# A change to a kernel

A Trainium2 kernel in raw Bass. Each change is traced through the code before it is run; then its result is given, and at the end why.

## The inputs

From the reference program:

~~~python
kernel_name = 'mk_decoder_preln_d1_seqx_r8_916a0b'
~~~

The reference program's inputs, by name, type and shape:

~~~text
x: float32 [4, 256, 256]
ctx_512: float32 [4, 256, 64]
L0_attn_W_in: float32 [4640, 256]
L0_attn_conv_w: float32 [4352, 4]
L0_attn_conv_b: float32 [4352]
L0_attn_D: float32 [32]
L0_attn_z_bias: float32 [256]
L0_attn_W_out: float32 [256, 256]
L0_xattn_W: float32 [1, 128]
L0_xattn_b: float32 [1]
L0_ffn_Wr: float32 [256, 7]
L0_ffn_br: float32 [7]
L0_ffn_gate_bias: float32 [7]
L0_ffn_Wup: float32 [7, 256, 256]
L0_ffn_bup: float32 [7, 256]
L0_ffn_Wgate: float32 [7, 256, 256]
L0_ffn_bgate: float32 [7, 256]
L0_ffn_Wdown: float32 [7, 256, 256]
L0_ffn_bdown: float32 [7, 256]
L0_ffn_Wsu: float32 [256, 256]
L0_ffn_bsu: float32 [256]
L0_ffn_Wsg: float32 [256, 256]
L0_ffn_bsg: float32 [256]
L0_ffn_Wsd: float32 [256, 256]
L0_ffn_bsd: float32 [256]
~~~

## The kernel

This version passes the check below. Parts that the changes do not touch are left out, as marked.

~~~python
from contextlib import ExitStack
import concourse.bass as bass
from concourse import mybir
P = 128
F32 = mybir.dt.float32
F32R = mybir.dt.float32r
I32 = mybir.dt.int32
BF16 = mybir.dt.bfloat16
ALU = mybir.AluOpType
ACT = mybir.ActivationFunctionType
AX = mybir.AxisListType
NSEQ, SEQ, DM = 4, 256, 256
T = NSEQ * SEQ // P
HALF = 512
KD = DM // P
NH, HD, NS = 32, 8, 64
PAIRS = NH // 2
TAPS = 4
C_X, C_B = 0, DM
C_C = C_B + NH * NS
C_Z = C_C + NH * NS
C_A = C_Z + DM
ZA = DM + NH
NE = 8
# ... lines 25 to 28 left out
P_SEM = 0.6
NEG = -1e30
CTX = 64
def decoder_layer(nc, x, ctx_in, W_in, conv_w, conv_b, D, z_bias, W_out, xw, xb, Wr, br, gate_bias,
# ... lines 33 to 37 left out
    with ExitStack() as stack:
        def sb(name, shape, dt=F32):
            return stack.enter_context(nc.sbuf_tensor(name, shape, dt))
        def sem(name):
            return stack.enter_context(nc.semaphore(name))
        bank = [stack.enter_context(nc.psum_tensor(f"bank{i}", [P, HALF], F32)) for i in range(8)]
        ident = sb("ident", [P, P])
        ident_bf = sb("ident_bf", [P, P], BF16)
        neg_tri = sb("neg_tri", [P, P])
        neg_ones = sb("neg_ones", [P, P])
# ... lines 48 to 60 stand in the diff
        xtok = sb("xtok", [P, T, DM])
        xsd = sb("xsd", [P, NSEQ, DM])
        y = sb("y", [P, T, DM])
        z = sb("z", [P, T, DM])
        sig = sb("sig", [P, T, DM])
        a_log = sb("a_log", [P, T, NH])
        neg_abs = sb("neg_abs", [P, T, NH])
        dts = sb("dts", [P, NH, T])
# ... lines 69 to 73 left out
        w_raw = [sb(f"w_raw{i}", [P, 2, DM]) for i in range(2)]
        parts = sb("parts", [P, 8, HALF], F32R)
        wth = [parts[:, i, :].rearrange("p (a k c) -> p a k c", a=2, k=KD) for i in range(2)]
        wtl = [parts[:, 2 + i, :].rearrange("p (a k c) -> p a k c", a=2, k=KD) for i in range(2)]
# ... lines 78 to 82 left out
        dec = [sb(f"dec{i}", [P, HALF]) for i in range(2)]
        g = [sb(f"g{i}", [P, HALF]) for i in range(2)]
# ... lines 85 to 89 left out
        wzh = sb("wzh", [P, KD, ZA], F32R)
        wzl = sb("wzl", [P, KD, ZA], F32R)
        zb = sb("zb", [P, DM])
        db = sb("db", [P, NH])
        woT = sb("woT", [P, KD, DM])
        yzT = [sb(f"yzT{i}", [P, DM]) for i in range(2)]
# ... lines 96 to 98 left out
        si = sb("si", [P, T])
        ew_raw = [sb(f"ew_raw{i}", [P, 3, KD * DM]) for i in range(2)]
        ewh = [sb(f"ewh{i}", [P, 3, KD, DM], F32R) for i in range(2)]
        ewl = [sb(f"ewl{i}", [P, 3, KD, DM], F32R) for i in range(2)]
        uh = sb("uh", [P, 4, HALF], F32R)
        ul = sb("ul", [P, 4, HALF], F32R)
        eh = parts[:, 0:4, :]
        el = parts[:, 4:8, :]
        b_rows = sb("b_rows", [2 * NE, DM])
        b_cols = sb("b_cols", [P, NE, 2, KD])
        eb = [sb(f"eb{i}", [P, 2, KD]) for i in range(2)]
        bd = sb("bd", [NE, DM])
        wr_raw = sb("wr_raw", [P, KD, 8])
        wrh = sb("wrh", [P, KD, 8], F32R)
        wrl = sb("wrl", [P, KD, 8], F32R)
# ... lines 114 to 120 left out
        prob = sb("prob", [P, T, NE])
        probT = sb("probT", [NE, T * P])
        lgT = probT
        u32 = conv[0][:].rearrange("p a (b n) -> p (a b) n", n=HALF)
        e32 = conv[1][:].rearrange("p a (b n) -> p (a b) n", n=HALF)
        xn = y
        wz_rawz = ew_raw[0][:, 0, :].rearrange("p (a d) -> p a d", a=2)
        wz_rawa = ew_raw[0][0:NH, 1, 0:DM]
# ... lines 129 to 143 left out
        norm_done, xn_done, xn2_done = sem("norm_done"), sem("xn_done"), sem("xn2_done")
        ut_turned, uth_done, utl_done = sem("ut_turned"), sem("uth_done"), sem("utl_done")
# ... lines 146 to 151 left out
        x_turned, x_read, y_init, z_ready = sem("x_turned"), sem("x_read"), sem("y_init"), sem("z_ready")
        misc_turned, misc_read, wj_done = sem("misc_turned"), sem("misc_read"), sem("wj_done")
        ctx_turned, ctx_read = sem("ctx_turned"), sem("ctx_read")
        pair_done, pair_read = sem("pair_done"), sem("pair_read")
        proj_done, acc_first, tap_done = sem("proj_done"), sem("acc_first"), sem("tap_done")
        expo_done, exp_done, cb_done = sem("expo_done"), sem("exp_done"), sem("cb_done")
        g_done, y_done = sem("g_done"), sem("y_done")
        b_turned, b_read, st_done, st_read = sem("b_turned"), sem("b_read"), sem("st_done"), sem("st_read")
# ... lines 160 to 167 stand in the diff
        prob_done, prob_turned, prob_read = sem("prob_done"), sem("prob_turned"), sem("prob_read")
        bdn_done, bdn_read = sem("bdn_done"), sem("bdn_read")
        ewh_done, ewl_done = sem("ewh_done"), sem("ewl_done")
        up_done, up_read, uh_done, ul_done = sem("up_done"), sem("up_read"), sem("uh_done"), sem("ul_done")
        gate2_done, silu2_done, e_done = sem("gate2_done"), sem("silu2_done"), sem("e_done")
        eh_done, el_done, down_done, acc_done = sem("eh_done"), sem("el_done"), sem("down_done"), sem("acc_done")
        def at_least(eng, s, n):
            if not isinstance(n, int) or n > 0:
                eng.wait_ge(s, n)
        def over_pairs(eng, body):
            body(1, 0, 1)
            with eng.Fori(1, PAIRS // 2 - 1) as k:
                body(2 * k, k, 0)
                body(2 * k + 1, k, 1)
            for n in range(PAIRS - 2, PAIRS + 1):
                body(n, n // 2, n % 2)
        def last(n, ahead):
            return isinstance(n, int) and n + ahead > PAIRS
        def over_experts(eng, body):
            for e in range(2):
                body(e, e // 2, e % 2)
            with eng.Fori(1, NE // 2 - 1) as k:
                body(2 * k, k, 0)
                body(2 * k + 1, k, 1)
            for e in range(NE - 2, NE):
# ... lines 193 to 195 left out
        def _(sp):
            def rows(w, m):
                if isinstance(m, int) and m == 0:
# ... lines 199 to 217 left out
            for i in range(2):
                sp.dma_start(xres[:, 4 * i:4 * i + 4, :], x_v[:, 4 * i:4 * i + 4, :]).then_inc(x_in[i], 16)
            load_w(0, 0)
            sp.dma_start(wz_rawz, W_in[C_Z:C_Z + DM, :].rearrange("(a p) d -> p a d", p=P)).then_inc(wz_in, 16)
# ... lines 222 to 233 left out
            for dst, src in ((b_rows[0:NR, :], bup), (b_rows[NR:NE, :], bsu.unsqueeze(0)),
                             (b_rows[NE:NE + NR, :], bgate), (b_rows[NE + NR:2 * NE, :], bsg.unsqueeze(0)),
                             (bd[0:NR, :], bdown), (bd[NR:NE, :], bsd.unsqueeze(0)),
# ... lines 237 to 254 left out
            def load_expert(e, q):
                at_least(sp, ewl_done, 3 * (e - 1))
                for j, w in enumerate((Wup, Wgate, Wdown)):
                    sp.dma_start(ew_raw[q][:, j, :].rearrange("p (k d) -> p k d", k=KD),
# ... lines 259 to 265 left out
            at_least(sp, ewl_done, 3 * (NE - 2))
            for j, w in enumerate((Wsu, Wsg, Wsd)):
                sp.dma_start(ew_raw[1][:, j, :].rearrange("p (k d) -> p k d", k=KD),
                             w.rearrange("(k p) d -> p k d", p=P)).then_inc(ew_in[1], 16)
            for i in range(4):
                sp.wait_ge(acc_done, T * (NE - 1) + 2 * i + 2)
                sp.dma_start(out_v[:, 2 * i:2 * i + 2, :], xres[:, 2 * i:2 * i + 2, :]).then_inc(y_out, 16)
            sp.wait_ge(y_out, 64)
        @block.gpsimd
        def _(pool):
            steps = [0]
            def link(ins):
                steps[0] += 1
                ins.then_inc(const_chain, 1)
                pool.wait_ge(const_chain, steps[0])
# ... lines 281 to 310 left out
            for b in range(NSEQ):
                ins = pool.tensor_tensor(by_head(xsd[:, b, :]), by_head(xtok[:, 2 * b, :]),
                                         sdec[:, b, :].unsqueeze(2).to_broadcast([P, NH, HD]), ALU.mult)
            link(ins)
            prepare(1, 1)
            pool.wait_ge(small_in, 12 * 16)
            for t in range(T):
                ins = pool.tensor_tensor(by_head(y[:, t, :]), by_head(xtok[:, t, :]),
                                         db[:].unsqueeze(2).to_broadcast([P, NH, HD]), ALU.mult)
            ins.then_inc(y_init, 1)
            pool.wait_ge(za_read, 2 * T)
            pool.tensor_tensor(z[:], z[:], zb[:].unsqueeze(1).to_broadcast([P, T, DM]), ALU.add).then_inc(z_ready, 1)
            def body(n, k, q):
# ... lines 324 to 340 stand in the diff
                pool.tensor_copy(eb[q][:], b_cols[:, bass.ds(e, 1), :, :].rearrange("p e a k -> p (e a) k")).then_inc(eb_done, 1)
                for v in range(4):
# ... lines 343 to 350 stand in the diff
                                       ALU.subtract).then_inc(el_done, 1)
            over_experts(pool, expert)
        @block.scalar
        def _(act):
            steps = [0]
            def link(ins):
                steps[0] += 1
                ins.then_inc(act_chain, 1)
                act.wait_ge(act_chain, steps[0])
            def split_turned(i, b):
                h, k = i % 4 // 2, i % 2
                act.wait_ge(ut_turned, i + 1)
                act.copy(uth[:, k, HALF * h:HALF * (h + 1)], bank[b][:]).then_inc(uth_done, 1)
            def split_w(m, q):
                act.wait_ge(w_turned, m + 1)
                at_least(act, proj_done, 4 * (m - 1))
                act.copy(parts[:, q, :], bank[6][:]).then_inc(wth_done, 1)
            def first_tap(m, k, q, u):
                act.wait_ge(proj_done, 4 * m + u + 1)
                if u == 0:
                    act.wait_ge(taps_in[q], 48 * (k + 1))
# ... lines 372 to 382 stand in the diff
                act.copy(a_log[:, t, :], b[:, DM:ZA]).then_inc(za_read, 1)
                act.copy(z[:, t, :], b[:, 0:DM]).then_inc(za_read, 1)
            split_w(0, 0)
# ... lines 386 to 392 stand in the diff
            first_tap(0, 0, 0, 0)
            first_tap(0, 0, 0, 1)
            for t in range(4):
                evacuate_za(t)
            first_tap(0, 0, 0, 2)
            for t in range(4, 8):
                evacuate_za(t)
            act.wait_ge(nabs_done, 1)
            link(act.activation(neg_abs[:], neg_abs[:], ACT.Exp))
            first_tap(0, 0, 0, 3)
            act.activation(neg_abs[:], neg_abs[:], ACT.Ln, bias=1.0).then_inc(sp_done, 1)
            for i in range(2):
                act.wait_ge(ctx_turned, i + 1)
                act.copy(ctxT[:, HALF * i:HALF * (i + 1)], bank[(4, 7)[i]][0:CTX, :]).then_inc(ctx_read, 1)
            first_tap(1, 0, 1, 0)
            for i in range(2):
                act.wait_ge(x_turned, i + 1)
                act.copy(xtok[:, 2 * i:2 * i + 2, :].rearrange("p t d -> p (t d)"), bank[2 + i % 2][:]).then_inc(x_read, 1)
            act.wait_ge(misc_turned, 1)
            act.copy(b_cols[:].rearrange("p e a k -> p k a e"),
                     bank[6][:, 0:KD * 2 * NE].rearrange("p (k a e) -> p k a e", k=KD, a=2)).then_inc(misc_read, 1)
            first_tap(1, 0, 1, 1)
            for i in range(2, 4):
                act.wait_ge(x_turned, i + 1)
                act.copy(xtok[:, 2 * i:2 * i + 2, :].rearrange("p t d -> p (t d)"), bank[2 + i % 2][:]).then_inc(x_read, 1)
# ... lines 418 to 421 left out
            first_tap(1, 0, 1, 3)
            for i in range(2):
                act.wait_ge(pair_done, i + 1)
                act.copy(sig[:].rearrange("p (b c) d -> p b c d", c=2)[:, 2 * i:2 * i + 2, 0, :],
                         bank[2 + i][:].rearrange("p (b d) -> p b d", b=2)).then_inc(pair_read, 1)
            act.wait_ge(pair_done, 3)
            act.activation(si[:], bank[6][:, 0:T], ACT.Identity, bias=xbb[:, 0:1]).then_inc(pair_read, 1)
# ... lines 429 to 434 stand in the diff
                    act.wait_ge(expo_done, a + 1)
                    at_least(act, g_done, a - 1)
                    act.activation(dec[b][:], bank[4 + b][:], ACT.Exp).then_inc(exp_done, 1)
                    if not last(n, 1):
                        if u == 0:
                            at_least(act, inter_done, n - 1)
                        first_tap(n + 1, k + (q + 1) // 2, 1 - q, u)
                    if u == 0:
                        act.wait_ge(b_turned, n)
                        at_least(act, st_done, n - 1)
                        act.copy(btok[:].rearrange("p b k -> p (b k)"), bank[6][:]).then_inc(b_read, 1)
                    if u == 1:
                        act.wait_ge(st_done, n)
                        at_least(act, inter_done, n - 1)
                        s_v = bank[6][:, 0:NSEQ * 2 * HD].rearrange("p (b j d) -> p b j d", b=NSEQ, j=2)
                        for j in range(2):
                            r = slice(NS * j, NS * (j + 1))
# ... lines 452 to 466 stand in the diff
            over_pairs(act, body)
            act.wait_ge(ew_in[0], 48)
            split_expert(0, 0)
            for t in range(T):
# ... lines 471 to 487 stand in the diff
                                   bias=eb[q][:, 0, v % 2:v % 2 + 1]).then_inc(up_read, 1)
                    if first:
                        act.wait_ge(up_read, v + 1)
                        act.copy(uh[:, v, :], u32[:, v, :]).then_inc(uh_done, 1)
                if first:
                    act.wait_ge(pexp_in, 1)
                    act.activation(lg[:], lg[:], ACT.Exp).then_inc(pexp_done, 1)
                if not (isinstance(e, int) and e == NE - 1):
# ... lines 496 to 498 left out
                def round_e(v):
                    act.wait_ge(e_done, 4 * e + v + 1)
                    at_least(act, down_done, 4 * e)
                    act.copy(eh[:, v, :], e32[:, v, :]).then_inc(eh_done, 1)
                for v in range(4):
                    act.wait_ge(gate2_done, 4 * e + v + 1)
                    at_least(act, el_done, 4 * (e - 1) + v + 1)
                    act.activation(e32[:, v, :], bank[v][:], ACT.Silu,
# ... lines 507 to 513 stand in the diff
                round_e(3)
            over_experts(act, expert)
        @block.vector
        def _(dve):
            steps = [0]
            def link(ins):
# ... lines 520 to 533 stand in the diff
                for _ in range(3):
                    link(dve.scalar_tensor_tensor(out=nt0[:, s], in0=rstd[:, s], scalar=-0.5, in1=rstd[:, s],
                                                  op0=ALU.mult, op1=ALU.mult))
# ... lines 537 to 547 stand in the diff
                s = slice(HALF * h, HALF * (h + 1))
                dve.wait_ge(uth_done, i + 1)
                dve.tensor_tensor(utl[:, k, s], bank[b][:], f32(uth[:, k, s]), ALU.subtract).then_inc(utl_done, 1)
            def rest_w(m, q):
                dve.wait_ge(wth_done, m + 1)
                dve.tensor_tensor(parts[:, 2 + q, :], bank[6][:],
                                  f32(parts[:, q, :]), ALU.subtract).then_inc(wtl_done, 1)
            def other_taps(m, q, u):
                j, h = u // 2, u % 2
                src = bank[u % 2][:].rearrange("p (b l) -> p b l", b=2)
                dst = conv[q][:, j, HALF * h:HALF * (h + 1)].rearrange("p (b l) -> p b l", b=2)
                dve.wait_ge(acc_first, 4 * m + u + 1)
                for d in range(1, TAPS):
                    if d > 1:
                        dve.wait_ge(tap_done, 3 * (4 * m + u) + d - 1)
                    dve.scalar_tensor_tensor(
                        out=dst[:, :, d:SEQ], in0=src[:, :, 0:SEQ - d], scalar=taps[q][:, j, TAPS - 1 - d:TAPS - d],
                        in1=dst[:, :, d:SEQ], op0=ALU.mult, op1=ALU.add).then_inc(tap_done, 1)
# ... lines 566 to 573 stand in the diff
            for k in range(KD):
                dve.wait_ge(wzh_done, k + 1)
                dve.tensor_tensor(wzl[:, k, :], bank[4 + k][:, 0:ZA], f32(wzh[:, k, :]), ALU.subtract).then_inc(wzl_done, 1)
            rest_turned(2, 2)
            rest_turned(3, 3)
            other_taps(0, 0, 0)
            rest_w(1, 1)
            other_taps(0, 0, 1)
            other_taps(0, 0, 2)
            dve.wait_ge(za_read, 2 * T)
            dve.scalar_tensor_tensor(out=neg_abs[:], in0=a_log[:], scalar=-1.0, in1=a_log[:],
                                     op0=ALU.mult, op1=ALU.min).then_inc(nabs_done, 1)
            other_taps(0, 0, 3)
            dve.wait_ge(sp_done, 1)
            dve.scalar_tensor_tensor(out=dts[:].rearrange("p h t -> p t h"), in0=a_log[:], scalar=0.0, in1=neg_abs[:],
                                     op0=ALU.max, op1=ALU.add).then_inc(dt_done, 1)
# ... lines 590 to 598 left out
            dve.tensor_copy(cpartsT[:, 2, :, :], cumT[:]).then_inc(cpart_done, 1)
            other_taps(1, 1, 1)
            dve.wait_ge(cum_done, 1)
            link(dve.tensor_copy(cum[:], bank[7][:, 0:T * NH].rearrange("p (h t) -> p h t", t=T)))
            tot = bank[7][:, T * NH:2 * T * NH].rearrange("p (h b c) -> p b c h", c=2, h=NH)
            dve.tensor_tensor(sdec[:], tot[:, :, 0, :], cum[:].rearrange("p h (b c) -> p b c h", c=2)[:, :, 0, :],
                              ALU.subtract).then_inc(cum_read, 1)
            other_taps(1, 1, 2)
# ... lines 607 to 614 stand in the diff
                                  ecum[:, :, bass.ds(2 * (n - 1), 2)].unsqueeze(3).to_broadcast([P, NSEQ, 2, HD]),
                                  ALU.mult).then_inc(y_step, 1)
                c0 = 2 * HD * (n - 1)
                dst = y[:, :, bass.ds(c0, 2 * HD)]
                dve.tensor_tensor(dst, bank[7][:, 0:2 * T * HD].rearrange("p (t d) -> p t d", t=T), dst,
                                  ALU.add).then_inc(y_step, 1)
                odd = y[:].rearrange("p (b c) d -> p b c d", c=2)[:, :, 1, bass.ds(c0, 2 * HD)]
                dve.wait_ge(y_step, 3 * (n - 1) + 2)
                dve.tensor_tensor(odd, odd, yint[:].rearrange("p b j d -> p b (j d)"), ALU.add).then_inc(y_step, 1)
            def body(n, k, q):
                for u in range(4):
                    a, b = 4 * (n - 1) + u, u % 2
                    dve.wait_ge(exp_done, a + 1)
                    dve.wait_ge(cb_done, a + 1)
                    at_least(dve, y_done, a - 1)
                    dve.tensor_tensor(g[b][:], bank[2 + b][:], dec[b][:], ALU.mult).then_inc(g_done, 1)
                    if not last(n, 1):
                        other_taps(n + 1, 1 - q, u)
                    if u == 0 and not (isinstance(n, int) and n == 1):
                        read_y(n - 1)
# ... lines 635 to 640 stand in the diff
                    link(dve.tensor_copy(wrh[:, :, 0:NR], wr_raw[:, :, 0:NR]))
                    dve.tensor_tensor(wrl[:, :, 0:NR], wr_raw[:, :, 0:NR], f32(wrh[:, :, 0:NR]),
                                      ALU.subtract).then_inc(wr_done, 1)
            def rest_expert(e, q):
                for j in range(3):
                    dve.wait_ge(ewh_done, 3 * e + j + 1)
                    dve.tensor_tensor(ewl[q][:, j, :, :].rearrange("p k d -> p (k d)"), ew_raw[q][:, j, :],
                                      f32(ewh[q][:, j, :, :].rearrange("p k d -> p (k d)")), ALU.subtract).then_inc(ewl_done, 1)
            over_pairs(dve, body)
# ... lines 650 to 676 stand in the diff
                link(dve.tensor_tensor(lg[:], bank[6][:, 0:T * 8].rearrange("p (t e) -> p t e", t=T)[:, :, 0:NR],
                                       brb[:, 0:1, :].to_broadcast([P, T, NR]), ALU.add))
                link(dve.tensor_tensor(bg[:], lg[:], brb[:, 1:2, :].to_broadcast([P, T, NR]), ALU.add))
                me = bg[:].unsqueeze(3).to_broadcast([P, T, NR, NR])
                other = bg[:].unsqueeze(2).to_broadcast([P, T, NR, NR])
                dve.tensor_tensor(gt[:], other, me, ALU.is_gt)
                link(dve.tensor_tensor(ge[:], other, me, ALU.is_ge))
                link(dve.tensor_tensor(ge[:].rearrange("p t a b -> p t (a b)"), ge[:].rearrange("p t a b -> p t (a b)"),
                                       earlier[:].rearrange("p a b -> p (a b)").unsqueeze(1).to_broadcast([P, T, NR * NR]),
                                       ALU.mult))
                link(dve.tensor_tensor(gt[:], gt[:], ge[:], ALU.max))
                link(dve.tensor_reduce(sel[:], gt[:], AX.X, ALU.add))
                link(dve.tensor_scalar(sel[:], sel[:], TOPK - 0.5, None, ALU.is_lt))
                link(dve.tensor_scalar(bg[:], sel[:], -NEG, NEG, ALU.mult, ALU.add))
                link(dve.tensor_tensor(lg[:], lg[:], sel[:], ALU.mult))
                link(dve.tensor_tensor(lg[:], lg[:], bg[:], ALU.add))
# ... lines 693 to 695 left out
                link(dve.tensor_reduce(mx[:], lg[:], AX.X, ALU.add))
                link(dve.reciprocal(mx[:], mx[:]))
                dve.tensor_tensor(prob[:, :, 0:NR], lg[:], mx[:].unsqueeze(2).to_broadcast([P, T, NR]),
                                  ALU.mult).then_inc(prob_done, 1)
            def accumulate(e):
                for t in range(T):
                    dve.wait_ge(down_done, 4 * e + t // 2 + 1)
                    dve.scalar_tensor_tensor(out=xres[:, t, :], in0=bank[4 + t // 2][:, DM * (t % 2):DM * (t % 2 + 1)],
                                             scalar=prob[:, t, bass.ds(e, 1)], in1=xres[:, t, :],
                                             op0=ALU.mult, op1=ALU.add).then_inc(acc_done, 1)
            def expert(e, k, q):
                first, second, final = (isinstance(e, int) and e == i for i in (0, 1, NE - 1))
                for v in range(4 * (not first)):
                    dve.wait_ge(up_read, 4 * e + v + 1)
# ... lines 710 to 722 stand in the diff
                    accumulate(e - 1)
                if not final:
                    rest_expert(e + 1, 1 - q)
                for v in range(4):
                    dve.wait_ge(silu2_done, 4 * e + v + 1)
                    dve.tensor_tensor(e32[:, v, :], e32[:, v, :], u32[:, v, :], ALU.mult).then_inc(e_done, 1)
            over_experts(dve, expert)
            dve.wait_ge(acc_done, T * (NE - 1))
            accumulate(NE - 1)
        @block.tensor
        def _(pe):
            def three(dst, passes, n):
                for k in range(n):
                    for i, (left, right) in enumerate(passes(k)):
                        ins = pe.matmul(dst, left, right, start=(k == 0 and i == 0), stop=(k == n - 1 and i == 2))
                return ins
            def turn_w(m, k, q, waits):
                pe.wait_ge(w_in[q], 16 * (k + 1))
                waits()
                for j in range(2):
                    for d in range(KD):
# ... lines 744 to 746 left out
            def project(m, q, u):
                j, h = u // 2, u % 2
                s = slice(HALF * h, HALF * (h + 1))
                if u == 0:
                    pe.wait_ge(wtl_done, m + 1)
                if isinstance(m, int) and m == 0 and u < 2:
                    pe.wait_ge(utl_done, 2 * u + 2)
                at_least(pe, tap_done, 3 * (4 * m + u - 1))
                three(bank[u % 2][:], lambda k: [(wth[q][:, j, k, :], uth[:, k, s]), (wth[q][:, j, k, :], utl[:, k, s]),
# ... lines 756 to 762 stand in the diff
            pe.wait_ge(const_done, 1)
            turn_w(0, 0, 0, lambda: None)
            pe.wait_ge(wz_in, 32)
            for k in range(KD):
                for j in range(2):
                    pe.transpose(bank[4 + k][:, j * P:(j + 1) * P], wz_rawz[:, j, k * P:(k + 1) * P], ident[:])
                pe.transpose(bank[4 + k][:, DM:ZA], wz_rawa[:, k * P:(k + 1) * P], ident[0:NH, 0:NH]).then_inc(wz_turned, 1)
            for i in range(4):
                turn_tokens(i, i)
            turn_w(1, 0, 1, lambda: pe.wait_ge(wtl_done, 1))
            def project_za(t):
                if t == 0:
                    pe.wait_ge(wzl_done, KD)
                    pe.wait_ge(utl_done, 4)
                at_least(pe, za_read, 2 * (t - 3))
                s = slice(t * P, (t + 1) * P)
                three(bank[2 + t % 4][:, 0:ZA], lambda k: [(uth[:, k, s], wzh[:, k, :]), (uth[:, k, s], wzl[:, k, :]),
                                                           (utl[:, k, s], wzh[:, k, :])], KD).then_inc(za_done, 1)
# ... lines 781 to 790 left out
            for k in range(KD):
                ins = pe.transpose(bank[6][:, k * 2 * NE:(k + 1) * 2 * NE], b_rows[:, k * P:(k + 1) * P], ident[0:2 * NE, 0:2 * NE])
# ... lines 793 to 795 left out
            for k in range(KD):
# ... lines 797 to 833 left out
            for i in range(2):
                pe.matmul(bank[2 + i][:], wj_rep[:], ctxT[:, HALF * i:HALF * (i + 1)], start=True, stop=True).then_inc(pair_done, 1)
# ... lines 836 to 839 left out
            turn_w(2, 1, 0, lambda: pe.wait_ge(pair_read, 3))
# ... lines 841 to 856 left out
            def body(n, k, q):
                for u in range(4):
# ... lines 859 to 869 left out
                    r = slice(NS * j, NS * (j + 1))
                    for i in range(4):
                        s = slice((4 * h + i) * P, (4 * h + i + 1) * P)
# ... lines 873 to 877 left out
                    if u == 0:
                        if not (isinstance(n, int) and n == 1):
                            weigh(n - 1, 1 - q, 3)
                        pe.wait_ge(wtl_done, min(n + 2, PAIRS + 1) if isinstance(n, int) else n + 2)
# ... lines 882 to 904 left out
            weigh(PAIRS, 0, 3)
            def turn_yz(t):
                pe.wait_ge(yz_done, t + 1)
                at_least(pe, yz_read, t - 2)
                for k in range(KD):
# ... lines 910 to 913 left out
            for t in range(T):
                o = bank[t // 2][:, DM * (t % 2):DM * (t % 2 + 1)]
                pe.matmul(o, ident[:], xres[:, t, :], start=True, stop=False)
                pe.wait_ge(yz_read, t + 1)
                for k in range(KD):
                    ins = pe.matmul(o, yzT[t % 2][:, k * P:(k + 1) * P], woT[:, k, :], start=False, stop=(k == KD - 1))
                if t % 2:
# ... lines 921 to 928 stand in the diff
                    n, m = v // 2, v % 2
                    s = slice(HALF * n, HALF * (n + 1))
                    c = slice(P * m, P * (m + 1))
                    at_least(pe, silu2_done, 4 * (e - 1) + v + 1)
                    if isinstance(e, int) and e == 0 and m == 0:
                        pe.wait_ge(utl_done, 6 + 2 * n)
                    three(bank[v][:], lambda k: [(ewh[q][:, 0, k, c], uth[:, k, s]), (ewh[q][:, 0, k, c], utl[:, k, s]),
                                                 (ewl[q][:, 0, k, c], uth[:, k, s])], KD).then_inc(up_done, 1)
            def gate(e, q, tiles=range(4)):
                for v in tiles:
                    n, m = v // 2, v % 2
                    c = slice(P * m, P * (m + 1))
# ... lines 941 to 943 left out
                    three(bank[v][:], lambda k: [(ewh[q][:, 1, k, c], uh[:, 2 * n + k, :]),
                                                 (ewh[q][:, 1, k, c], ul[:, 2 * n + k, :]),
                                                 (ewl[q][:, 1, k, c], uh[:, 2 * n + k, :])], KD).then_inc(gate2_done, 1)
            def down(e, q):
                for t in range(T):
                    n = t // 4
                    if t % 4 == 0:
# ... lines 951 to 957 stand in the diff
                                lambda k: [(eh[:, 2 * n + k, s], ewh[q][:, 2, k, :]), (eh[:, 2 * n + k, s], ewl[q][:, 2, k, :]),
# ... lines 959 to 971 stand in the diff
                    ins = pe.transpose(bank[6][:, t * 8:(t + 1) * 8], lgT[:, t * P:(t + 1) * P], ident[0:NE, 0:NE])
                ins.then_inc(gate_done, 1)
            def turn_prob():
                pe.wait_ge(prob_done, 1)
                for i in range(2):
                    for t in range(4):
                        ins = pe.transpose(bank[4 + i][0:NE, t * P:(t + 1) * P], prob[:, 4 * i + t, :], ident[:])
                    ins.then_inc(prob_turned, 1)
            def down_biases():
                pe.wait_ge(prob_read, 2)
                for i in range(4):
                    for t in range(2):
                        tt = 2 * i + t
                        ins = pe.matmul(bank[4 + i][:, DM * t:DM * (t + 1)], probT[:, tt * P:(tt + 1) * P], bd[:],
                                        start=True, stop=True)
# ... lines 987 to 994 stand in the diff
                    turn_prob()
                    gate(0, 0, range(2, 4))
                    down_biases()
                else:
                    up(e, q)
                    down(e - 1, 1 - q)
                    gate(e, q)
            over_experts(pe, expert)
            down(NE - 1, 1)
# ... lines 1004 to 1007 left out
_OUTS = [((NSEQ, SEQ, DM), 'float32')]
def kernel(**inputs):
# ... lines 1010 to 1019 left out
    for i, (shape, dtype) in enumerate(_OUTS):
# ... lines 1021 to 1026 left out
~~~

## The check

Each version is built for the chip and then run in the instruction-level simulator with its race detector on. The run must end, and the outputs must be finite and agree with the reference within bounds. A version can fail by a data race, a semaphore race, a deadlock, NaN or inf, wrong values, a read of memory that it has not written, or a refusal by the build. The simulator fills memory that was never written with NaN and refuses most reads of bytes that still belong to an earlier tile.

## Change 1, to the kernel above

~~~diff
--- before.py
+++ after.py
@@ -48,13 +48,13 @@
         mask = sb("mask", [P, 4, P], BF16)
         earlier = sb("earlier", [P, NR, NR])
         xres = sb("xres", [P, T, DM])
-        stats = sb("stats", [P, T, 6])
-        mv = sb("mv", [P, T, 2])
-        var = sb("var", [P, T])
-        bits = sb("bits", [P, T], I32)
-        rstd = sb("rstd", [P, T])
-        nt0 = sb("nt0", [P, T])
-        nt1 = sb("nt1", [P, T])
+        stats = sb("stats", [P, 2 * T, 6])
+        mv = sb("mv", [P, 2 * T, 2])
+        var = sb("var", [P, 2 * T])
+        bits = sb("bits", [P, 2 * T], I32)
+        rstd = sb("rstd", [P, 2 * T])
+        nt0 = sb("nt0", [P, 2 * T])
+        nt1 = sb("nt1", [P, 2 * T])
         shift = sb("shift", [P, T])
         uth = sb("uth", [P, KD, T * P], F32R)
         utl = sb("utl", [P, KD, T * P], F32R)
@@ -160,8 +160,8 @@
         inter_done, y_step = sem("inter_done"), sem("y_step")
         eb_done = sem("eb_done")
         xp_done = sem("xp_done")
-        sig_done, silu_done, sig_scaled, shifted = sem("sig_done"), sem("silu_done"), sem("sig_scaled"), sem("shifted")
-        lg_done, lgT_read, shift_done = sem("lg_done"), sem("lgT_read"), sem("shift_done")
+        sig_done, silu_done, sig_scaled = sem("sig_done"), sem("silu_done"), sem("sig_scaled")
+        lg_done, lgT_read = sem("lg_done"), sem("lgT_read")
         yz_done, yz_turned, yz_read = sem("yz_done"), sem("yz_turned"), sem("yz_read")
         o_done, o_read = sem("o_done"), sem("o_read")
         wr_done, gate_done, pexp_in, pexp_done = sem("wr_done"), sem("gate_done"), sem("pexp_in"), sem("pexp_done")
@@ -324,17 +324,10 @@
                 if not last(n, 1):
                     at_least(pool, y_done, 4 * (n - 1))
                     prepare(n + 1, 1 - q)
-                if isinstance(n, int) and n == 1:
+                if isinstance(n, int) and n == PAIRS:
                     pool.wait_ge(sig_done, 8)
                     pool.tensor_scalar(sig[:], sig[:], P_SEM, None, ALU.mult).then_inc(sig_scaled, 1)
             over_pairs(pool, body)
-            def add_shift():
-                pool.wait_ge(shift_done, 1)
-                pool.wait_ge(xn_done, 8)
-                pool.wait_ge(xn2_done, 8)
-                for t in range(T):
-                    ins = pool.tensor_scalar(xres[:, t, :], xres[:, t, :], shift[:, t:t + 1], None, ALU.add)
-                ins.then_inc(shifted, 1)
             def expert(e, k, q):
                 if isinstance(e, int) and e == 0:
                     pool.wait_ge(misc_read, 2)
@@ -343,8 +336,6 @@
                     pool.wait_ge(uh_done, 4 * e + v + 1)
                     pool.tensor_tensor(ul[:, v, :], u32[:, v, :], f32(uh[:, v, :]),
                                        ALU.subtract).then_inc(ul_done, 1)
-                if isinstance(e, int) and e == 0:
-                    add_shift()
                 for v in range(4):
                     pool.wait_ge(eh_done, 4 * e + v + 1)
                     pool.tensor_tensor(el[:, v, :], e32[:, v, :], f32(eh[:, v, :]),
@@ -372,11 +363,11 @@
                 j, h = u // 2, u % 2
                 act.activation(conv[q][:, j, HALF * h:HALF * (h + 1)], bank[u % 2][:], ACT.Identity,
                                bias=tap_b[q][:, j:j + 1], scale=taps[q][:, j, TAPS - 1:TAPS]).then_inc(acc_first, 1)
-            def normalise(g4):
-                act.wait_ge(norm_done, g4)
-                for t in range(4, 8):
-                    act.activation(xn[:, t, :], xres[:, t, :], ACT.Identity, bias=nt1[:, t:t + 1],
-                                   scale=rstd[:, t:t + 1]).then_inc(xn2_done, 1)
+            def normalise(c, tiles, rounds):
+                act.wait_ge(norm_done, rounds)
+                for i, t in enumerate(tiles):
+                    act.activation(xn[:, t, :], xres[:, t, :], ACT.Identity, bias=nt1[:, c + i:c + i + 1],
+                                   scale=rstd[:, c + i:c + i + 1]).then_inc(xn2_done, 1)
             def evacuate_za(t):
                 act.wait_ge(za_done, t + 1)
                 b = bank[2 + t % 4]
@@ -386,7 +377,7 @@
             for k in range(KD):
                 act.wait_ge(wz_turned, k + 1)
                 act.copy(wzh[:, k, :], bank[4 + k][:, 0:ZA]).then_inc(wzh_done, 1)
-            normalise(1)
+            normalise(4, range(4, 8), 1)
             for i in range(4):
                 split_turned(i, i)
             split_w(1, 1)
@@ -429,6 +420,19 @@
             split_w(2, 0)
             act.wait_ge(misc_turned, 2)
             act.copy(woT[:].rearrange("p k d -> p (k d)"), bank[5][:]).then_inc(misc_read, 1)
+            def table_work(n, u):
+                tiles = {(1, 1): (1, 3), (1, 2): (5, 7), (1, 3): (0, 2), (PAIRS - 2, 0): (4, 6)}.get((n, u), ())
+                for t in tiles:
+                    act.wait_ge(pair_read, 3)
+                    if t == 0:
+                        act.wait_ge(sig_done, 4)
+                    act.activation(sig[:, t, :], sig[:, t - t % 2, :], ACT.Sigmoid,
+                                   bias=si[:, t:t + 1]).then_inc(sig_done, 1)
+                half = {(PAIRS - 2, 2): 0, (PAIRS - 1, 0): 1}.get((n, u))
+                if half is not None:
+                    act.wait_ge(z_ready, 1)
+                    h = slice(4 * half, 4 * half + 4)
+                    act.activation(z[:, h, :], z[:, h, :], ACT.Silu).then_inc(silu_done, 1)
             def body(n, k, q):
                 for u in range(4):
                     a, b = 4 * (n - 1) + u, u % 2
@@ -452,15 +456,8 @@
                             act.copy(state[r, :, j, :], s_v[r, :, j, :]).then_inc(st_read, 1)
                     if u == 2 and not last(n, 2):
                         split_w(n + 2, q)
-                if isinstance(n, int) and n == 1:
-                    act.wait_ge(pair_read, 3)
-                    for t in (1, 3, 5, 7, 0, 2, 4, 6):
-                        if t == 0:
-                            act.wait_ge(sig_done, 4)
-                        act.activation(sig[:, t, :], sig[:, t - t % 2, :], ACT.Sigmoid,
-                                       bias=si[:, t:t + 1]).then_inc(sig_done, 1)
-                    act.wait_ge(z_ready, 1)
-                    act.activation(z[:], z[:], ACT.Silu).then_inc(silu_done, 1)
+                    if isinstance(n, int):
+                        table_work(n, u)
             def split_expert(e, q):
                 for j in range(3):
                     act.copy(ewh[q][:, j, :, :].rearrange("p k d -> p (k d)"), ew_raw[q][:, j, :]).then_inc(ewh_done, 1)
@@ -471,17 +468,21 @@
                 act.wait_ge(yz_turned, t + 1)
                 at_least(act, o_done, (t - 2) // 2 + 1 if t > 1 else 0)
                 act.copy(yzT[t % 2][:], bank[4 + t % 3][:, 0:DM]).then_inc(yz_read, 1)
-            normalise(2)
-            for i in range(4, 8):
-                split_turned(i, i)
+            normalise(T, range(4), 2)
+            split_turned(4, 4)
+            split_turned(5, 5)
+            def copy_logits(i):
+                act.wait_ge(lg_done, i + 1)
+                act.copy(lgT[:, HALF * i:HALF * (i + 1)], bank[4 + i][0:NE, :]).then_inc(lgT_read, 1)
             def expert(e, k, q):
                 first = isinstance(e, int) and e == 0
-                if first:
-                    for i in range(2):
-                        act.wait_ge(lg_done, i + 1)
-                        act.copy(lgT[:, HALF * i:HALF * (i + 1)], bank[4 + i][0:NE, :]).then_inc(lgT_read, 1)
                 act.wait_ge(eb_done, e + 1)
                 for v in range(4):
+                    if first and v == 2:
+                        split_turned(6, 6)
+                        split_turned(7, 7)
+                    if first and v % 2 == 0:
+                        copy_logits(v // 2)
                     act.wait_ge(up_done, 4 * e + v + 1)
                     at_least(act, e_done, 4 * (e - 1) + v + 1)
                     act.activation(u32[:, v, :], bank[v][:], ACT.Identity,
@@ -507,7 +508,7 @@
                                    bias=eb[q][:, 1, v % 2:v % 2 + 1]).then_inc(silu2_done, 1)
                     if v:
                         round_e(v - 1)
-                    if first and v == 2:
+                    if first and v == 1:
                         for i in range(2):
                             act.wait_ge(prob_turned, i + 1)
                             act.copy(probT[:, HALF * i:HALF * (i + 1)], bank[4 + i][0:NE, :]).then_inc(prob_read, 1)
@@ -520,14 +521,14 @@
                 steps[0] += 1
                 ins.then_inc(dve_chain, 1)
                 dve.wait_ge(dve_chain, steps[0])
-            def norm_stats(tile):
-                s = slice(0, T)
-                for t in range(T):
-                    ins = dve.bn_stats(stats[:, t, :], tile(t))
+            def moments(first, tiles, tile):
+                for i, t in enumerate(tiles):
+                    ins = dve.bn_stats(stats[:, first + i, :], tile(t))
                 link(ins)
-                for t in range(T):
-                    ins = dve.bn_aggr(mv[:, t, :], stats[:, t, :])
+                for i in range(len(tiles)):
+                    ins = dve.bn_aggr(mv[:, first + i, :], stats[:, first + i, :])
                 link(ins)
+            def inverse_roots(s):
                 link(dve.tensor_scalar(var[:, s], mv[:, s, 1], EPS, None, ALU.add))
                 link(dve.tensor_scalar(bits[:, s], var[:, s].bitcast(I32), 1, None, ALU.logical_shift_right))
                 link(dve.tensor_scalar(rstd[:, s].bitcast(I32), bits[:, s], -1, ROOT_GUESS, ALU.mult, ALU.add))
@@ -537,11 +538,12 @@
                     link(dve.tensor_tensor(nt0[:, s], nt0[:, s], var[:, s], ALU.mult))
                     link(dve.scalar_tensor_tensor(out=rstd[:, s], in0=nt0[:, s], scalar=1.5, in1=rstd[:, s],
                                                   op0=ALU.add, op1=ALU.mult))
-            def normalise():
-                dve.scalar_tensor_tensor(out=nt1[:], in0=mv[:, :, 0], scalar=-1.0, in1=rstd[:],
+                dve.scalar_tensor_tensor(out=nt1[:, s], in0=mv[:, s, 0], scalar=-1.0, in1=rstd[:, s],
                                          op0=ALU.mult, op1=ALU.mult).then_inc(norm_done, 1)
-                for t in range(4):
-                    dve.tensor_scalar(xn[:, t, :], xres[:, t, :], mv[:, t, 0:1], rstd[:, t:t + 1],
+            def normalise(first, tiles):
+                for i, t in enumerate(tiles):
+                    c = first + i
+                    dve.tensor_scalar(xn[:, t, :], xres[:, t, :], mv[:, c, 0:1], rstd[:, c:c + 1],
                                       ALU.subtract, ALU.mult).then_inc(xn_done, 1)
             def rest_turned(i, b):
                 h, k = i % 4 // 2, i % 2
@@ -566,8 +568,9 @@
             def from_x(t):
                 dve.wait_ge(x_in[t // 4], 16)
                 return xres[:, t, :]
-            norm_stats(from_x)
-            normalise()
+            moments(0, range(T), from_x)
+            inverse_roots(slice(0, T))
+            normalise(0, range(4))
             rest_w(0, 0)
             rest_turned(0, 0)
             rest_turned(1, 1)
@@ -607,8 +610,6 @@
             other_taps(1, 1, 3)
             rest_w(2, 0)
             def read_y(n):
-                if isinstance(n, int) and n == 1:
-                    dve.wait_ge(y_init, 1)
                 dve.wait_ge(y_done, 4 * n)
                 dve.wait_ge(inter_done, n)
                 dve.tensor_tensor(yint[:], bank[7][:, 2 * T * HD:2 * T * HD + NSEQ * 2 * HD].rearrange("p (b j d) -> p b j d", b=NSEQ, j=2),
@@ -635,6 +636,7 @@
                     if u == 2 and not last(n, 2):
                         rest_w(n + 2, q)
                 if isinstance(n, int) and n == 1:
+                    dve.wait_ge(y_init, 1)
                     dve.wait_ge(small_in, 12 * 16)
                     dve.memset(f32(wrh[:]), 0.0)
                     link(dve.memset(f32(wrl[:]), 0.0))
@@ -650,27 +652,38 @@
             rest_expert(0, 0)
             read_y(PAIRS)
             dve.wait_ge(y_step, 3 * PAIRS)
-            dve.wait_ge(silu_done, 1)
+            dve.wait_ge(silu_done, 2)
             for t in range(T):
                 dve.tensor_tensor(y[:, t, :], y[:, t, :], z[:, t, :], ALU.mult).then_inc(yz_done, 1)
             def from_projection(t):
                 dve.wait_ge(o_done, t // 2 + 1)
                 return bank[t // 2][:, DM * (t % 2):DM * (t % 2 + 1)]
-            norm_stats(from_projection)
-            link(dve.tensor_scalar(nt0[:], rstd[:], 1 - P_SEM, 1.0, ALU.mult, ALU.add))
-            dve.scalar_tensor_tensor(out=shift[:], in0=mv[:, :, 0], scalar=-(1 - P_SEM), in1=rstd[:],
-                                     op0=ALU.mult, op1=ALU.mult).then_inc(shift_done, 1)
-            dve.wait_ge(sig_scaled, 1)
-            for t in range(T):
-                dve.scalar_tensor_tensor(out=xres[:, t, :], in0=from_projection(t), scalar=nt0[:, t:t + 1],
-                                         in1=sig[:, t, :], op0=ALU.mult, op1=ALU.add).then_inc(o_read, 1)
             def from_residual(t):
                 dve.wait_ge(o_read, t + 1)
                 return xres[:, t, :]
-            norm_stats(from_residual)
-            normalise()
-            for i in range(4, 8):
-                rest_turned(i, i)
+            def second_block(tiles):
+                s = slice(tiles[0], tiles[-1] + 1)
+                dve.wait_ge(norm_done, 2 + tiles[0] // 4)
+                link(dve.tensor_scalar(nt0[:, s], rstd[:, s], 1 - P_SEM, 1.0, ALU.mult, ALU.add))
+                link(dve.tensor_scalar(shift[:, s], nt1[:, s], 1 - P_SEM, None, ALU.mult))
+                for t in tiles:
+                    dve.scalar_tensor_tensor(out=xres[:, t, :], in0=from_projection(t), scalar=nt0[:, t:t + 1],
+                                             in1=sig[:, t, :], op0=ALU.mult, op1=ALU.add).then_inc(o_read, 1)
+            dve.wait_ge(sig_scaled, 1)
+            moments(0, range(4), from_projection)
+            inverse_roots(slice(0, 4))
+            second_block(range(4))
+            moments(T, range(4), from_residual)
+            moments(4, range(4, 8), from_projection)
+            inverse_roots(slice(4, 12))
+            second_block(range(4, 8))
+            moments(12, range(4, 8), from_residual)
+            rest_turned(4, 4)
+            rest_turned(5, 5)
+            inverse_roots(slice(12, 16))
+            normalise(12, range(4, 8))
+            rest_turned(6, 6)
+            rest_turned(7, 7)
             def route():
                 dve.wait_ge(gate_done, 1)
                 dve.wait_ge(const_done, 2)
@@ -710,13 +723,12 @@
                     at_least(dve, gate2_done, 4 * e)
                     dve.tensor_copy(uh[:, v, :], u32[:, v, :]).then_inc(uh_done, 1)
                 if second:
-                    dve.wait_ge(shifted, 1)
-                    for i in range(4):
-                        dve.wait_ge(bdn_done, i + 1)
-                        dve.tensor_tensor(xres[:, 2 * i:2 * i + 2, :].rearrange("p t d -> p (t d)"),
-                                          bank[4 + i][:], xres[:, 2 * i:2 * i + 2, :].rearrange("p t d -> p (t d)"),
-                                          ALU.add).then_inc(bdn_read, 1)
-                    dve.wait_ge(bdn_read, 4)
+                    for t in range(T):
+                        dve.wait_ge(bdn_done, t // 2 + 1)
+                        dve.scalar_tensor_tensor(out=xres[:, t, :], in0=bank[4 + t // 2][:, DM * (t % 2):DM * (t % 2 + 1)],
+                                                 scalar=shift[:, t:t + 1], in1=xres[:, t, :],
+                                                 op0=ALU.add, op1=ALU.add).then_inc(bdn_read, 1)
+                    dve.wait_ge(bdn_read, T)
                 if first:
                     route()
                 else:
@@ -756,7 +768,10 @@
                                                  (wtl[q][:, j, k, :], uth[:, k, s])], KD).then_inc(proj_done, 1)
             def turn_tokens(i, b):
                 h, k = i % 4 // 2, i % 2
-                pe.wait_ge((xn_done, xn2_done)[h], 4 * (i // 4) + 4)
+                if i < 4:
+                    pe.wait_ge((xn_done, xn2_done)[h], 4)
+                else:
+                    pe.wait_ge((xn2_done, xn_done)[h], 8)
                 for t in range(4):
                     ins = pe.transpose(bank[b][:, t * P:(t + 1) * P], xn[:, 4 * h + t, k * P:(k + 1) * P], ident[:])
                 ins.then_inc(ut_turned, 1)
@@ -921,8 +936,8 @@
                     ins.then_inc(o_done, 1)
                 if t + 2 < T:
                     turn_yz(t + 2)
-            for i in range(4, 8):
-                turn_tokens(i, i)
+            turn_tokens(4, 4)
+            turn_tokens(5, 5)
             def up(e, q, tiles=range(4)):
                 pe.wait_ge(ewl_done, 3 * (e + 1))
                 for v in tiles:
@@ -951,7 +966,7 @@
                         pe.wait_ge(el_done, 4 * e + 2 * n + 2)
                     if t % 2 == 0:
                         if isinstance(e, int) and e == 0:
-                            pe.wait_ge(bdn_read, t // 2 + 1)
+                            pe.wait_ge(bdn_read, t + 2)
                         at_least(pe, acc_done, T * (e - 1) + t + 2)
                     s = slice((t % 4) * P, (t % 4 + 1) * P)
                     ins = three(bank[4 + t // 2][:, DM * (t % 2):DM * (t % 2 + 1)],
@@ -959,13 +974,12 @@
                                            (el[:, 2 * n + k, s], ewh[q][:, 2, k, :])], KD)
                     if t % 2:
                         ins.then_inc(down_done, 1)
-            def logits():
+            def logits(i):
                 pe.wait_ge(wr_done, 1)
-                for i in range(2):
-                    pe.wait_ge(utl_done, 6 + 2 * i)
-                    s = slice(HALF * i, HALF * (i + 1))
-                    three(bank[4 + i][0:NE, :], lambda k: [(wrh[:, k, :], uth[:, k, s]), (wrh[:, k, :], utl[:, k, s]),
-                                                           (wrl[:, k, :], uth[:, k, s])], KD).then_inc(lg_done, 1)
+                pe.wait_ge(utl_done, 6 + 2 * i)
+                s = slice(HALF * i, HALF * (i + 1))
+                three(bank[4 + i][0:NE, :], lambda k: [(wrh[:, k, :], uth[:, k, s]), (wrh[:, k, :], utl[:, k, s]),
+                                                       (wrl[:, k, :], uth[:, k, s])], KD).then_inc(lg_done, 1)
             def turn_logits():
                 pe.wait_ge(lgT_read, 2)
                 for t in range(T):
@@ -987,8 +1001,11 @@
                     ins.then_inc(bdn_done, 1)
             def expert(e, k, q):
                 if isinstance(e, int) and e == 0:
-                    logits()
+                    logits(0)
                     up(0, 0, range(2))
+                    turn_tokens(6, 6)
+                    turn_tokens(7, 7)
+                    logits(1)
                     turn_logits()
                     up(0, 0, range(2, 4))
                     gate(0, 0, range(2))
~~~

### Trace

1. Hunks in order.
- Statistics buffers `stats, mv, var, bits, rstd, nt0, nt1` grow from T=8 to 2T=16 columns.
- Semaphores `shifted` and `shift_done` go.
- Pool: `sig` is scaled at n == PAIRS instead of n == 1, and `add_shift` is removed.
- ACT: `normalise(c, tiles, rounds)` takes a column base and a count. `table_work` spreads the Sigmoid and Silu calls. `split_turned(6)` and `(7)` move into expert 0, whose logits copies become `copy_logits` calls at v == 0 and v == 2, and the `probT` copy moves to v == 1.
- DVE: `norm_stats` becomes `moments` and `inverse_roots`; the latter ends with the `norm_done` increment. The second normalisation is cut into halves of four tiles. The `y_init` wait moves, and the bias addition folds in `shift`, with `bdn_read` counted per tile.
- PE: `turn_tokens` swaps its semaphores for i >= 4. `logits(i)` is split, tokens 6 and 7 are turned inside expert 0, and `down` waits `bdn_read` at t + 2.

2. Space. Each added column is 4 bytes per partition: stats 8·6·4 = 192, mv 64, five others 32 each = 160. The growth is 416 bytes. The total cannot be formed from the printed lines, and the growth is small.

3. Sigmoid and Silu. `over_pairs` calls n = 1 as an int, then loop values, then 14, 15, 16 as ints. `table_work` handles (1,1) tiles 1,3; (1,2) tiles 5,7; (1,3) tiles 0,2; (14,0) tiles 4,6. Odd tiles read the even source before the even tile is overwritten in place. `act.wait_ge(sig_done, 4)` before t == 0 covers all four odd tiles. The pool waits `sig_done, 8` at n = 16, reached after ACT's n = 14. Silu halves run at (14,2) and (15,0), two increments, and DVE waits `silu_done, 2`. Nothing disagrees here.

4. `y_init`. Before, its wait stood in `read_y` under a guard for the int n == 1, which no call meets, since body n = 2 runs with a loop value. Now DVE awaits it at the end of body n = 1, and `read_y(1)` is first called in body n = 2 on the same queue. The pool raises it before its pair loop, so there is no cycle. Closed by `dve.wait_ge(y_init, 1)`.

5. Count `norm_done` by hand, since `inverse_roots` now owns it and is called four times.
- `inverse_roots(slice(0, T))`: 1, columns 0..7 (first norm).
- `inverse_roots(slice(0, 4))`: 2, columns 0..3 (projection moments of tiles 0..3).
- `inverse_roots(slice(4, 12))`: 3, columns 4..7 (projection, tiles 4..7) and 8..11 (residual, tiles 0..3).
- `inverse_roots(slice(12, 16))`: 4, columns 12..15.

`second_block(range(4))` waits 2 + 0 = 2, and `second_block(range(4, 8))` waits 2 + 1 = 3. Both match the columns of `rstd` and `nt1` that they read.

6. Who waits on ACT? The first call, `normalise(4, range(4, 8), 1)`, reads columns 4..7 after count 1: right. The second is `normalise(T, range(4), 2)`. With c = 8 it reads `nt1[:, 8:9]` to `nt1[:, 11:12]`, the same columns of `rstd`, and `xres[:, 0..3, :]`, after `act.wait_ge(norm_done, 2)`. Columns 8..11 are written only by the call that raises the count to 3. Does count 2 imply them by any other route?

7. DVE order after count 2: `second_block(range(4))` writes `xres` tiles 0..3 (`o_read` 1..4), then `moments(T, range(4), from_residual)`, `moments(4, ...)`, then `inverse_roots(slice(4, 12))` with its chain of links. All of this follows the increment to 2. ACT's preceding waits are `yz_turned` up to 8 and `o_done` up to 3, from PE, which depend on `yz_done` and `yz_read`, not on `second_block`. ACT does not wait for `o_read` either. So no printed edge runs from DVE's writes of `xres[:, 0..3, :]` or of columns 8..11 to ACT's reads. The Trainium skill's overview says that engines run in parallel and synchronise only through semaphores, so queue position on DVE gives ACT nothing.

8. What do the bytes hold? Columns 8..15 did not exist before this change, and the first norm fills only 0..7. When the count turns 2, DVE still has two linked `tensor_scalar` operations, four residual writes, bn operations and a Newton chain to run, while ACT is free to issue as soon as its yz copies are done. So the natural schedule reads unwritten `rstd[:, 8]`, and DVE's write to `xres[:, 0, :]` also falls unordered against ACT's read. Even on a lucky late schedule the pairs stay unordered: ACT read against DVE write of `xres`, `rstd` and `nt1`. This is a true conflict, and the NaN in `xn` is its consequence.

9. Remaining places, briefly. `turn_tokens` for i = 4,5 (h = 0) waits `xn2_done` 8: ACT gives 4 + 4. For i = 6,7 (h = 1) it waits `xn_done` 8: DVE gives 4 + 4 by `normalise(12, range(4, 8))`. On DVE that last call is preceded by its own `inverse_roots(slice(12, 16))`, but `normalise` issues no wait on `norm_done`; it reads `mv` (linked) and `rstd` (last Newton step linked), not `nt1`, so it is ordered.

10. Banks. `logits(0)` writes bank 4 after `utl_done` 6, which follows the reads of banks 4 and 5. `logits(1)` writes bank 5 after `utl_done` 8. Banks 0 to 3 are rewritten by `up` only after that same DVE progress, past both second blocks. Tokens 6 and 7 go to banks 6 and 7, whose earlier yz and y reads are done by then. `turn_logits` takes bank 6 after `lgT_read` 2, which follows `utl_done` 8.

11. Deadlock question in expert 0. PE runs logits(0), up 0 and 1, turns 6 and 7, logits(1). ACT runs `copy_logits(0)`, u32 0 and 1, splits 6 and 7, `copy_logits(1)`. DVE runs rests 4 and 5, normalise, rests 6 and 7. Each waits only on earlier work of the others. The `probT` copy at v == 1 needs `turn_prob`, which PE does after `gate` on tiles 0 and 1, so Silu 0 and 1 are reachable first. No cycle appears.

12. Bias fold. `shift` = 0.4·`nt1` = −0.4·mean·rstd, as before, and the norm does not see a per-token constant. `bdn_read` reaches 8, and `down` at t = 0, 2, 4, 6 waits 2, 4, 6, 8, covering both halves of each bank.

13. Weighing. The one fault is ACT's `normalise(T, range(4), 2)`, one round short of the write of columns 8..11 and ahead of the residual writes. It is unordered on every schedule. NaN from unwritten columns, or a report of that read, may accompany it depending on timing. The forecast is that the race detector reports unordered accesses between ACT and DVE on `xres`, `rstd` or `nt1`.

Verdict before the run: it fails with a data race (chance of passing: 3 in 100).

### Result

The version read memory that it had not written, or went out of bounds.

~~~text
RuntimeError: Attempt to read data for sbuf tensor nt1 (id: 19) accessed memory that's uninitialized
~~~

## Trying a fix

Steps 6 to 8 found this fault: the message's unwritten `nt1` is the bias of ACT's `normalise(T, range(4), 2)`, which starts at column 8. The wait needs count 3, raised by `inverse_roots(slice(4, 12))` after DVE's `o_read` waits; no other printed `normalise` call has this slip.

~~~diff
--- before.py
+++ after.py
@@ -469,5 +469,5 @@
                 at_least(act, o_done, (t - 2) // 2 + 1 if t > 1 else 0)
                 act.copy(yzT[t % 2][:], bank[4 + t % 3][:, 0:DM]).then_inc(yz_read, 1)
-            normalise(T, range(4), 2)
+            normalise(T, range(4), 3)
             split_turned(4, 4)
             split_turned(5, 5)
~~~

Count 3 follows the writes of `nt1` and `rstd` columns 8 to 11, and the `o_read` waits before it cover `xres` tiles 0 to 3. No deadlock appears: DVE needs `o_done` 4, for which ACT has already made its eight yz copies. The increment to 4 follows DVE's own wait for 3. Space is unchanged. The remaining risk is a fault in the reordered expert 0, which the first stop would have hidden. Chance of passing: 89 in 100.

The patched version passed the check.

The run confirms that one count cures the fault, and that no second fault was hidden in the reordered expert 0. The patched version was not run on a chip. Count 3 is the first that follows both the column writes and the `xres` writes, so no lower count would do. It gives up ACT's release at count 2, which was never sound, and keeps the whole change.

## Why change 1 failed

The deciding rule is the check's own: an activation that reads its bias from SBUF bytes that nothing has written is refused. Before the change, DVE's `normalise` raised `norm_done`, once per normalisation, and the projection's statistics raised nothing. Count 2 therefore stood for the residual's statistics. A chip would likely be harmed too: by the Trainium skill's overview, engines synchronise only through semaphores, so ACT could normalise with stale scale and bias and possibly an old `xres`.

The trace in hindsight. Steps 5 to 8 found the cause. Step 13 ranked the reports wrongly: it put a race report first because the accesses are unordered on every schedule, and said that NaN or a report of the unwritten read "may accompany it". What was not weighed is which report stops the run first. Columns 8 to 11 had no earlier writer, so an early ACT read ends the run there.

Step 8 also called NaN in `xn` the consequence, though a refused read produces no value. The passing run bears out step 11's finding of no cycle in expert 0. Step 10's claim that banks 6 and 7 are free held as well, but it left unquoted what it rests on, such as `read_y(PAIRS)` before the `yz_done` increments for bank 7.

To carry over. When a change widens a buffer and splits one counted round into several, match each waiter's count to the call that writes the values it is meant to read, which need not be the first write of those columns. If the columns have no earlier writer and the read comes before their write in the simulated run, expect the unwritten-read refusal before a race report on them.
